# A change to a kernel

A Trainium2 kernel in raw Bass. Each change is traced through the code before it is run; then its result is given, and at the end why.

## The inputs

From the reference program:

~~~python
kernel_name = 'mk_xattn_seq_d1_seqx_r2_71ac46'
~~~

The reference program's inputs, by name, type and shape:

~~~text
x: float32 [16, 1024, 512]
ctx_1024: float32 [16, 64, 512]
mask_BxSxS2_ik1: int32 [16, 1024, 64]
L0_xattn_Wq: float32 [512, 1024]
L0_xattn_bq: float32 [1024]
L0_xattn_Wk: float32 [512, 1024]
L0_xattn_bk: float32 [1024]
L0_xattn_Wv: float32 [512, 1024]
L0_xattn_bv: float32 [1024]
L0_xattn_Wo: float32 [1024, 512]
L0_xattn_bo: float32 [512]
L0_xattn_gamma: float32 [512]
L0_xattn_beta: float32 [512]
~~~

## The kernel

This version passes the check below. Parts that the changes do not touch are left out, as marked.

~~~python
from contextlib import ExitStack
import concourse.bass as bass
from concourse import mybir
F32 = mybir.dt.float32
F16 = mybir.dt.float16
BF16 = mybir.dt.bfloat16
I32 = mybir.dt.int32
ALU = mybir.AluOpType
ACT = mybir.ActivationFunctionType
AX = mybir.AxisListType
P = 128
B, T, D = 16, 1024, 512
H, DK, NK = 16, 64, 64
HD = H * DK
HK = H * NK
DC = D // P
NP = HD // P
GB = 2
NG = B // GB
TT = 512
UB = T // TT
UNITS = GB * UB
NU = B * UB
TB = TT // P
KC = GB * NK
GT = NP * DC // 2
UT = NP * GB
QU = 4
FT = GT + UT
SBANKS, GBANKS, OBANKS, RBANKS = 2, 4, 4, 3
EARLY = NP // 2
W_SCALE, CTX_SCALE, X_SCALE = 64.0, 4.0, 4.0
K_SCALE, G_SCALE = 8.0, 16.0
V_SCALE, U_SCALE, P_SCALE = 32.0, 64.0, 1024.0
MASKED = -1.0e30
TINY, LN_EPS = 1e-15, 1e-5
COPIES = 3
def build(nc, xT, x, ctxT, maskT, wk, wqT, wv, wo, bk, bq, bv, bo, gamma, beta,
          sel_sum_d, sel_bc_d, part_d, out):
    scores_d = nc.dram_tensor("scores", (NU - UB, P, NP * TT), F32, kind="Internal").ap()
    u_d = nc.dram_tensor("u_halves", (B, P, NP * 2 * D), F16, kind="Internal").ap()
    with ExitStack() as ctx:
        def sb(name, shape, dt=F32, scope=ctx):
            return scope.enter_context(nc.sbuf_tensor(name, shape, dt))
        s32 = sb("s32", [P, 2, NP, TT])
        sel_sum, sel_bc = sb("sel_sum", [P, NP // 2, 32]), sb("sel_bc", [P, NP, 2, P], BF16)
        least = sb("least", [P, 1])
        score_max, key_max, neg_max = sb("score_max", [P, 1]), sb("key_max", [P, 1]), sb("neg_max", [P, 1])
        scores_phase(nc, xT, ctxT, maskT, wk, wqT, wv, wo, bk, bq, bv, sel_bc_d, scores_d, u_d,
                     s32, sel_bc, score_max, least)
        output_phase(nc, x, scores_d, u_d, bo, gamma, beta, sel_sum_d, part_d, out,
                     s32, sel_sum, sel_bc, score_max, least, key_max, neg_max)
def split_product(pe, out, lhs, rhs, first, last):
    (lhs_hi, lhs_lo), (rhs_hi, rhs_lo) = lhs, rhs
    pe.matmul(out, lhs_hi, rhs_hi, start=first, stop=False)
    pe.matmul(out, lhs_hi, rhs_lo, start=False, stop=False)
    return pe.matmul(out, lhs_lo, rhs_hi, start=False, stop=last)
def add_product(pe, out, lhs, rhs):
    (lhs_hi, lhs_lo), (rhs_hi, rhs_lo) = lhs, rhs
    pe.matmul(out, lhs_hi, rhs_hi, start=False, stop=False, skip_group_check=True)
    pe.matmul(out, lhs_hi, rhs_lo, start=False, stop=False, skip_group_check=True)
    return pe.matmul(out, lhs_lo, rhs_hi, start=False, stop=False, skip_group_check=True)
def project_heads(pe, banks, w_hi, w_lo, ctx_hi, ctx_lo, ready, pairs=range(NP)):
    for p in pairs:
        o = banks[p // 4][:, (p % 4) * KC:(p % 4 + 1) * KC]
        cols = slice(p * P, (p + 1) * P)
        for c in range(DC):
            mm = split_product(pe, o, (w_hi[:, c, cols], w_lo[:, c, cols]),
                               (ctx_hi[:, c, :], ctx_lo[:, c, :]), c == 0, c == DC - 1)
        if p % 4 == 3:
            mm.then_inc(ready, 1)
def rows_of(h):
    return slice(h * DK, (h + 1) * DK)
def of_head(kv, h, rows):
    return kv[rows_of(rows), :, :, h, :].rearrange("r p b k -> r (p b) k")
def projected(kv32, h):
    return kv32[rows_of(h), :, :].rearrange("r p (b k) -> r (p b) k", b=GB)
def split_heads(dve, kv_lo, kv_hi, kv32, scale, done):
    for h in range(2):
        dve.scalar_tensor_tensor(of_head(kv_lo, h, h), projected(kv32, h), scale, of_head(kv_hi, h, h),
                                 ALU.mult, ALU.subtract).then_inc(done, 1)
def fold_head_outputs(pe, bank, kv_hi, kv_lo, wo2, p, b):
    for k, half in enumerate((kv_hi, kv_lo)):
        for h in range(2):
            mm = pe.matmul(bank[rows_of(h), :], half[:, p, b, h, :], wo2[:, p, h, :],
                           start=(k == 0), stop=(k == 1), skip_group_check=True)
    return mm
def scores_phase(nc, xT, ctxT, maskT, wk, wqT, wv, wo, bk, bq, bv, sel_bc_d, scores_d, u_d,
                 s32, sel_bc, score_max, least):
    with ExitStack() as ctx:
        def sb(name, shape, dt=F32):
            return ctx.enter_context(nc.sbuf_tensor(name, shape, dt))
        def sem(name):
            return ctx.enter_context(nc.semaphore(name))
        def bank(name):
            return ctx.enter_context(nc.psum_tensor(name, [P, 512], F32))
# ... lines 97 to 134 left out
        def chunk(i):
            return weights[i // 4][i % 4]
        def weight_parts(i):
            c, w32_i = i % 4, staging(i)
            if i // 4 in (0, 2):
                hi, lo = (wk_hi, wk_lo) if i < 4 else (wv_hi, wv_lo)
                yield hi[:, c, :], lo[:, c, :], w32_i
            else:
                w2 = wq2 if i < 8 else wo2
                for h in range(2):
                    yield (*(w2[rows_of(rows), 2 * c:2 * c + 2, h, :] for rows in (h, 1 - h)),
                           w32_i[rows_of(h), :].rearrange("r (p d) -> r p d", p=2))
        def staging(i):
            if i < 8:
                return s32[:, i // 4, 2 * (i % 4):2 * (i % 4) + 2, :].rearrange("r p t -> r (p t)")
            return w32[:, i % 2, :]
        def w_loaded(i):
            return (w_in[i], 16) if i < 8 else (staged_in[i % 2], 16 * ((i - 8) // 2 + 1))
        split_behind = [{0: 8, 1: 9, 2: 10, 3: 11, 5: 12, 7: 13}, {1: 14, 3: 15}]
        quad_behind = [{}, {6: 0}, {1: 1, 4: 2, 7: 3}, {}]
        def u_tile(g, q, j):
            return g * FT + GT + QU * q + j, QU * q + j
        def u_half(q, j, half):
            return u_out[:, q % 2, j // 2, j % 2, half, :]
        block = ctx.enter_context(nc.Block())
        @block.sync
        def _(sp):
            def load_weight(i):
                if i >= 10:
                    sp.wait_ge(w_lo_done, i - 1)
                sp.dma_start(staging(i), chunk(i)).then_inc(w_loaded(i)[0], 16)
            def load_sel():
                sp.wait_ge(w_lo_done, 16)
                for i in range(2):
                    sp.dma_start(w32[:, i, :], sel_bc_d[i]).then_inc(w_loaded(16 + i)[0], 16)
            def load_ctx(g):
                sp.dma_start(ctx32[:, :, :], ctxT[:, :, bass.ds(g * KC, KC)].rearrange("c p k -> p c k"))\
                  .then_inc(ctx_in, 16)
            def load_x(n, b, u):
                sp.wait_ge(x_lo_done, n + 1)
                sp.dma_start(x32[:, u % 2, :, :],
                             xT[bass.ds(b, 1), :, :, (u % 2) * TT:(u % 2 + 1) * TT]
                             .rearrange("a c p t -> p (a c) t")).then_inc(x_in[u % 2], 16)
            def load_mask(b):
                sp.wait_ge(mask_ready, b + 1)
                for h in range(2):
                    sp.dma_start(mask32[h * NK:(h + 1) * NK, :],
                                 maskT[bass.ds(b, 1), :, :].rearrange("a k t -> (a k) t")).then_inc(mask_in, 16)
            def store_scores(n, u):
                sp.wait_ge(s_masked, (n + 2) * NP)
                sp.dma_start(scores_d[bass.ds(n, 1), :, :].rearrange("a p n -> p (a n)"),
                             s32[:, u % 2, :, :].rearrange("r p t -> r (p t)")).then_inc(s_stored[u % 2], 16)
            def store_u(g, q):
                for b in range(GB):
                    sp.wait_ge(f_lo_done, g * FT + GT + QU * q + 2 * (b + 1) + GBANKS)
                    sp.dma_start(u_d[bass.ds(g * GB + b, 1), :, 4 * q * D:4 * (q + 1) * D].rearrange("a p n -> p (a n)"),
                                 u_out[:, q % 2, b, :, :, :].rearrange("r p k d -> r (p k d)"))\
                      .then_inc(u_stored[q % 2], 16)
# ... lines 193 to 195 left out
            for half, w in enumerate((bk, bv)):
                sp.dma_start(bkv[:, half, :], w).then_inc(small_in, 16)
            sp.dma_start(bq32[:, :], bq).then_inc(small_in, 16)
            for i in range(8):
# ... lines 200 to 203 left out
            def group(g, first, last):
                if first:
                    load_weight(8)
                    load_weight(9)
                load_mask(g * GB + 1)
                if not last:
                    sp.wait_ge(ctx_lo_done, g + 1)
                    load_ctx(g + 1)
                for u in range(UNITS):
                    if not (last and u >= UNITS - 2):
                        load_x(g * UNITS + u + 2, g * GB + (u + 2) // UB, u)
                    if u == 2 and not last:
                        load_mask(g * GB + 2)
                    for i in {0: range(10, 14), 1: range(14, 16)}.get(u, ()) if first else ():
                        load_weight(i)
                    if first and u == 2:
                        load_sel()
                    if u == 1:
                        store_u(g, 0)
                    if u == 2:
                        store_u(g, 1)
                        store_u(g, 2)
                    if not (last and u >= UNITS - UB):
                        store_scores(g * UNITS + u, u)
                    if u == 2:
                        store_u(g, 3)
# ... lines 230 to 237 left out
        def _(pe):
            pe.sem_inc(s_summed, 2 * NP)
            def project_keys(g):
                pe.wait_ge(ctx_lo_done, g + 1)
                pe.wait_ge(kv32_done, 2 * g * NP)
                project_heads(pe, ps_k, wk_hi, wk_lo, ctx_hi, ctx_lo, kv_summed)
            def project_values(g, first):
                pe.wait_ge(c_ready, g + 1)
                if first:
                    pe.wait_ge(w_lo_done, 12)
                project_heads(pe, ps_k, wv_hi, wv_lo, ctx_hi, ctx_lo, kv_summed)
            def bias(g, pairs):
                for p in pairs:
                    for b in range(GB):
                        o = ps_k[0][:, 2 * (GB * p + b):2 * (GB * p + b) + 2]
                        for k, half in enumerate((kv_hi, kv_lo)):
                            mm = pe.matmul(o, half[:, p, b, :, :].rearrange("r h k -> r (h k)"), bq2[:, p, :],
                                           start=(k == 0), stop=(k == 1))
                if p == NP - 1:
                    mm.then_inc(c_summed, 1)
            def fold_q(g, p):
                if p == 0:
                    pe.wait_ge(kv_hi_done, 8 * g + 4)
                    pe.wait_ge(kv_lo_done, 4 * g + 2)
                for i in (2 * p, 2 * p + 1):
# ... lines 263 to 265 left out
                    for j in range(2):
                        cols = slice((2 * dp + j) * P, (2 * dp + j + 1) * P)
                        for h in range(2):
                            for k, half in enumerate((kv_hi, kv_lo)):
                                mm = pe.matmul(tile[:, j, :, h, :], wq2[:, p, h, cols], half[:, p, :, h, :],
                                               start=(k == 0), stop=(k == 1))
                    mm.then_inc(f_summed, 1)
            def fold_o(g, q, first):
                if q == 0:
                    pe.wait_ge(kv_hi_done, 8 * g + 8)
                    pe.wait_ge(kv_lo_done, 4 * g + 4)
                if first:
                    pe.wait_ge(w_lo_done, 13 + q)
                for j in range(QU):
                    i, f = u_tile(g, q, j)
                    pe.wait_ge(f_lo_done, i + 1)
                    fold_head_outputs(pe, ps_f[f % GBANKS], kv_hi, kv_lo, wo2, 2 * q + j % 2, j // 2)\
                        .then_inc(f_summed, 1)
            def scores(g, u, first):
                n, b = g * UNITS + u, u // UB
                pe.wait_ge(x_lo_done, n + 3)
                for p in range(NP):
                    if u == 0 and p < NP - EARLY:
                        fold_q(g, EARLY + p)
                    if u == 0:
                        pe.wait_ge(f_lo_done, g * FT + 2 * p + 2 + GBANKS)
                    pe.wait_ge(s_out, n * NP + p + 1)
                    for c in range(DC):
                        mm = split_product(pe, ps_s[p % SBANKS][:, :],
                                           (g_hi[:, p, c, b, :], g_lo[:, p, c, b, :]),
                                           (x_hi[:, u % 2, c, :], x_lo[:, u % 2, c, :]), c == 0, c == DC - 1)
                    mm.then_inc(s_summed, 1)
                    if p in quad_behind[u]:
                        fold_o(g, quad_behind[u][p], first)
            def group(g, first, last):
                for p in range(EARLY):
                    fold_q(g, p)
                    bias(g, (2 * p, 2 * p + 1))
                for u in range(UNITS):
                    scores(g, u, first)
                    if u == 0:
                        project_values(g, first)
                    if u == 2 and not last:
                        project_keys(g + 1)
# ... lines 310 to 319 left out
        def _(act):
            act.sem_inc(s_out, SBANKS)
            def split_weight(i):
                act.wait_ge(*w_loaded(i))
                for hi, _, w in weight_parts(i):
                    rounded = act.activation(hi, w, ACT.Copy, scale=W_SCALE)
                rounded.then_inc(w_hi_done, 1)
            def split_ctx(g):
                act.wait_ge(ctx_in, 16 * (g + 1))
                if not (isinstance(g, int) and g == 0):
                    act.wait_ge(kv_summed, 4 * g)
                act.activation(ctx_hi[:, :, :], ctx32[:, :, :], ACT.Copy, scale=CTX_SCALE).then_inc(ctx_hi_done, 1)
            def round_x(g, u):
                act.wait_ge(x_in[u % 2], g * (8 * UNITS) + 16 * (u // 2 + 1))
                act.wait_ge(s_summed, (g * UNITS + u + 1) * NP)
                act.activation(x_hi[:, u % 2, :, :], x32[:, u % 2, :, :], ACT.Copy, scale=X_SCALE)\
                   .then_inc(x_hi_done, 1)
            def kv_out(i, half):
                if not (isinstance(i, int) and i == 0):
                    act.wait_ge(kv_lo_done, 2 * i)
                for p in range(NP):
                    if p % 4 == 0:
                        act.wait_ge(kv_summed, 2 * i + p // 4 + 1)
                    act.activation(kv32[:, p, :], ps_k[p // 4][:, (p % 4) * KC:(p % 4 + 1) * KC], ACT.Identity,
                                   bias=bkv[:, half, p:p + 1], scale=1 / (W_SCALE * CTX_SCALE)).then_inc(kv32_done, 1)
            def round_kv(i, scale, other):
                if not other:
                    act.wait_ge(kv32_done, NP * (i + 1))
                for h in range(2):
                    rows = 1 - h if other else h
                    act.activation(of_head(kv_hi, h, rows), projected(kv32, h), ACT.Copy, scale=scale)\
                       .then_inc(kv_hi_done, 1)
            def round_g(g, p):
                if p == 0:
                    act.wait_ge(s_summed, (g * UNITS + 2) * NP)
                for i in (2 * p, 2 * p + 1):
                    dp = i % 2
                    act.wait_ge(f_summed, g * FT + i + 1)
                    act.activation(g_hi[:, p, 2 * dp:2 * dp + 2, :, :].rearrange("r c b k -> r (c b k)"),
                                   ps_f[i % GBANKS][:, :], ACT.Copy, scale=G_SCALE / (W_SCALE * K_SCALE))\
                       .then_inc(f_hi_done, 1)
            def round_u(g, q, first):
                if not (first and q < 2):
                    act.wait_ge(u_stored[q % 2], 32 * (2 * g + q // 2))
                for j in range(QU):
                    i, f = u_tile(g, q, j)
                    act.wait_ge(f_summed, i + 1)
                    act.activation(u_half(q, j, 0), ps_f[f % GBANKS][:, :], ACT.Copy,
                                   scale=U_SCALE / (W_SCALE * V_SCALE)).then_inc(f_hi_done, 1)
            def copy_sel(i):
                act.wait_ge(*w_loaded(16 + i))
                act.activation(sel_bc[:, 4 * i:4 * i + 4, :, :].rearrange("r p t k -> r (p t k)"),
                               w32[:, i, :], ACT.Copy)
            def scores_out(g, u, first, last):
# ... lines 374 to 384 left out
                for p in range(NP):
# ... lines 386 to 389 left out
                    act.activation(s32[:, u % 2, p, :], ps_s[p % SBANKS][:, :], ACT.Identity, bias=c_bias[:, k:k + 1],
                                   scale=1 / (G_SCALE * X_SCALE)).then_inc(s_out, 1)
                    if u == 1 and p < 2:
                        round_kv(2 * g + 1, V_SCALE, p == 1)
# ... lines 394 to 405 left out
            def group(g, first, last):
                for p in range(EARLY):
                    round_g(g, p)
                for u in range(UNITS):
                    scores_out(g, u, first, last)
# ... lines 411 to 426 left out
        def _(dve):
# ... lines 428 to 436 left out
            def split_weight(i):
                dve.wait_ge(w_hi_done, i + 1)
                for hi, lo, w in weight_parts(i):
                    split = dve.scalar_tensor_tensor(lo, w, W_SCALE, hi, ALU.mult, ALU.subtract)
                split.then_inc(w_lo_done, 1)
            def split_ctx(g):
                dve.wait_ge(ctx_hi_done, g + 1)
                dve.scalar_tensor_tensor(ctx_lo[:, :, :], ctx32[:, :, :], CTX_SCALE, ctx_hi[:, :, :],
                                         ALU.mult, ALU.subtract).then_inc(ctx_lo_done, 1)
            def split_x(g, u):
                dve.wait_ge(x_hi_done, g * UNITS + u + 1)
                dve.scalar_tensor_tensor(x_lo[:, u % 2, :, :], x32[:, u % 2, :, :], X_SCALE, x_hi[:, u % 2, :, :],
                                         ALU.mult, ALU.subtract).then_inc(x_lo_done, 1)
            def split_kv(i, scale):
                dve.wait_ge(kv_hi_done, 4 * i + 2)
                split_heads(dve, kv_lo, kv_hi, kv32, scale, kv_lo_done)
            def split_g(g, p):
                for i in (2 * p, 2 * p + 1):
                    dp = i % 2
                    at = lambda a: a[:, p, 2 * dp:2 * dp + 2, :, :].rearrange("r c b k -> r (c b k)")
                    dve.wait_ge(f_hi_done, g * FT + i + 1)
                    dve.scalar_tensor_tensor(at(g_lo), ps_f[i % GBANKS][:, :], G_SCALE / (W_SCALE * K_SCALE), at(g_hi),
                                             ALU.mult, ALU.subtract).then_inc(f_lo_done, 1)
            def split_u(g, q):
                for j in range(QU):
                    i, f = u_tile(g, q, j)
                    dve.wait_ge(f_hi_done, i + 1)
                    dve.scalar_tensor_tensor(u_half(q, j, 1), ps_f[f % GBANKS][:, :], U_SCALE / (W_SCALE * V_SCALE),
                                             u_half(q, j, 0), ALU.mult, ALU.subtract).then_inc(f_lo_done, 1)
            def bias(g):
                dve.wait_ge(c_summed, g + 1)
                dve.wait_ge(s_out, g * UNITS * NP + SBANKS)
                for h in range(2):
                    c = ps_k[0][rows_of(h), 0:2 * NP * GB].rearrange("r (n h) -> r n h", h=2)[:, :, h]
                    scaled = dve.tensor_scalar(c_bias[rows_of(h), :], c, 1 / (W_SCALE * K_SCALE), None, ALU.mult)
                scaled.then_inc(c_ready, 1)
            def mask(g, j):
                b = g * GB + j
                dve.wait_ge(mask_in, 32 * (b + 1))
                dve.tensor_scalar(mask_add[:, j % GB, :], mask32[:, :], -MASKED, MASKED, ALU.mult, ALU.add)\
                   .then_inc(mask_ready, 1)
                dve.wait_ge(mask_ready, b + 2)
                dve.tensor_reduce(mask_min[:, :], mask_add[:, j % GB, :], axis=AX.X, op=ALU.min).then_inc(least_steps, 1)
                dve.wait_ge(least_steps, 2 * b + 2)
                dve.tensor_tensor(least[:, :], least[:, :], mask_min[:, :], ALU.min).then_inc(least_steps, 1)
            def raise_max(k, p):
                dve.wait_ge(s_masked, k + NP)
                dve.wait_ge(max_steps, k + 2)
                dve.tensor_tensor(score_max[:, :], score_max[:, :], tile_max[:, (p + 1) % 2:(p + 1) % 2 + 1],
                                  ALU.max).then_inc(max_steps, 1)
            def mask_scores(g, u, first, last):
                n, j, t0 = g * UNITS + u, u // UB, (u % UB) * TT
                for p in range(NP):
                    if u == 0 and p < NP - EARLY:
                        split_g(g, EARLY + p)
                    dve.wait_ge(s_out, n * NP + p + 1 + SBANKS)
                    raise_max(n * NP + p, p)
                    dve.tensor_tensor_reduce(s32[:, u % 2, p, :], s32[:, u % 2, p, :], mask_add[:, j, t0:t0 + TT],
# ... lines 495 to 510 left out
            def group(g, first, last):
                for p in range(EARLY):
                    split_g(g, p)
                bias(g)
                for u in range(UNITS):
                    mask_scores(g, u, first, last)
            split_ctx(0)
            dve.wait_ge(bq_done, 2)
            for h in range(2):
                dve.scalar_tensor_tensor(bq2[rows_of(1 - h), :, h], bq32[rows_of(h), :], W_SCALE,
                                         bq2[rows_of(h), :, h], ALU.mult, ALU.subtract).then_inc(bq_done, 1)
            dve.wait_ge(zeroed, 1)
            for i in range(8):
# ... lines 524 to 526 left out
            mask(0, 0)
            group(0, True, False)
            with dve.Fori(1, NG - 1) as g:
                group(g, False, False)
            group(NG - 1, False, True)
            raise_max(NU * NP, NP)
def output_phase(nc, x, scores_d, u_d, bo, gamma, beta, sel_sum_d, part_d, out,
                 s32, sel_sum, sel_bc, score_max, least, key_max, neg_max):
    HT = TT // 2
    with ExitStack() as ctx:
        def sb(name, shape, dt=F32):
            return ctx.enter_context(nc.sbuf_tensor(name, shape, dt))
        def sem(name):
            return ctx.enter_context(nc.semaphore(name))
        def bank(name):
            return ctx.enter_context(nc.psum_tensor(name, [P, 512], F32))
        u2 = sb("u2", [P, 2, NP, 2, D], F16)
        p_hi, p_lo = sb("p_hi", [P, 2, NP, TT], F16), sb("p_lo", [P, 2, NP, TT], F16)
        y32 = sb("y32", [P, UNITS, TB, D])
        gamma_b, beta_b, bo_b = sb("gamma_b", [P, D]), sb("beta_b", [P, D]), sb("bo_b", [P, D])
        part = sb("part", [P, 2])
        den = sb("den", [P, HT])
        r_hi, r_mid, r_all = sb("r_hi", [P, HT], BF16), sb("r_mid", [P, HT], BF16), sb("r_all", [P, 2, HT], BF16)
        stats, mean_var = sb("stats", [P, TB, 6]), sb("mean_var", [P, TB, 2])
        var_eps, rstd, shift = sb("var_eps", [P, TB]), sb("rstd", [P, TB]), sb("shift", [P, TB])
        minus_half, ln_eps = sb("minus_half", [P, 1]), sb("ln_eps", [P, 1])
        ps_sum = bank("ps_sum")
        r32, rest = ps_sum[:, HT:2 * HT], ps_sum[:, 0:HT]
        ps_bc = [bank(f"ps_bc{i}") for i in range(RBANKS)]
        ps_o = [bank(f"ps_o{i}") for i in range(OBANKS)]
        sum_in, affine_in, consts_done = sem("sum_in"), sem("affine_in"), sem("consts_done")
        key_max_done, max_local, max_global, max_done = (sem(n) for n in (
            "key_max_done", "max_local", "max_global", "max_done"))
        s_in = [sem(f"s_in{i}") for i in range(2)]
        u_in = [sem(f"u_in{i}") for i in range(2)]
        x_in = [sem(f"xres_in{i}") for i in range(UNITS)]
        exp_done, e_summed = sem("exp_done"), sem("e_summed")
        den_done, r_done, r_hi_done = sem("den_done"), sem("r_done"), sem("r_hi_done")
        rest_done, r_mid_done, r_all_done = sem("rest_done"), sem("r_mid_done"), sem("r_all_done")
        r_spread, p_scaled = sem("r_spread"), sem("p_scaled")
        p_hi_done, p_lo_done = sem("p_hi_done"), sem("p_lo_done")
        o_written = sem("o_written")
        o_summed, y_added, mean_done = sem("o_summed"), sem("y_added"), sem("mean_done")
        eps_added, rstd_done, shift_done = sem("eps_added"), sem("rstd_done"), sem("shift_done")
        normed, scaled, shifted, bo_filled = sem("normed"), sem("scaled"), sem("shifted"), sem("bo_filled")
        y_stored = [sem(f"y_stored{i}") for i in range(UNITS)]
        spread_at = {(0, 2): 0, (0, 5): 1, (1, 0): 2, (1, 3): 3, (1, 6): 4, (2, 1): 5, (2, 4): 6, (2, 7): 7}
        sums_at = (1, 7)
        def tokens(a, b, u):
            t0 = (u % UB) * TT
            return a[bass.ds(b, 1), t0:t0 + TT, :].rearrange("a (n p) d -> p (a n) d", p=P)
        block = ctx.enter_context(nc.Block())
        @block.sync
        def _(sp):
            def load_scores(n, u):
                sp.wait_ge(p_scaled, (n - 1) * NP)
                sp.dma_start(s32[:, u % 2, :, :].rearrange("r p t -> r (p t)"),
                             scores_d[bass.ds(n - UB, 1), :, :].rearrange("a p n -> p (a n)"))\
                  .then_inc(s_in[u % 2], 16)
            def load_x(g, u):
                s = u % UNITS
                sp.wait_ge(y_stored[s], 16 * g + 16 * (u // UNITS) + 16)
                sp.dma_start(y32[:, s, :, :], tokens(x, g * GB + u // UB, u)).then_inc(x_in[s], 16)
            def load_u(half, place):
                sp.dma_start(u2[:, half, :, :, :].rearrange("r p k d -> r (p k d)"),
                             u_d[bass.ds(place, 1), :, :].rearrange("a p n -> p (a n)")).then_inc(u_in[half], 16)
            def store_y(g, u):
                sp.wait_ge(shifted, (g * UNITS + u + 1) * TB)
                sp.dma_start(tokens(out, g * GB + u // UB, u % UNITS), y32[:, u % UNITS, :, :])\
                  .then_inc(y_stored[u % UNITS], 16)
            for i in range(UNITS):
                sp.sem_inc(y_stored[i], 16)
            sp.dma_start(sel_sum[:, :, :], sel_sum_d).then_inc(sum_in, 16)
            sp.dma_start(part[:, :], part_d).then_inc(sum_in, 16)
            load_u(0, B - 1)
            for to, of in ((gamma_b, gamma), (beta_b, beta), (bo_b, bo)):
                sp.dma_start(to[:, :], of.rearrange("(a d) -> a d", a=1).to_broadcast([P, D])).then_inc(affine_in, 16)
            load_x(0, 0)
            load_x(0, 1)
            def group(g, first, last):
                for u in range(UNITS):
                    if not (last and u >= UNITS - 2):
                        load_scores(g * UNITS + u + 2, u)
                        load_x(g, u + 2)
                    if u % UB == 0 and not (last and u == UB):
                        if not (first and u == 0):
                            sp.wait_ge(o_summed, (g * UNITS + u) * TB + 2 * TB)
                        load_u(1 - u // UB, g * GB + u // UB)
                    if not (first and u == 0):
                        store_y(g, u - 1)
            group(0, True, False)
            with sp.Fori(1, NG - 1) as g:
                group(g, False, False)
            group(NG - 1, False, True)
            for t in range(TB):
                sp.wait_ge(shifted, NU * TB - TB + t + 1)
                sp.dma_start(tokens(out, B - 1, UNITS - 1)[:, t, :], y32[:, UNITS - 1, t, :])\
                  .then_inc(y_stored[UNITS - 1], 16)
            for i in range(UNITS - 1):
                sp.wait_ge(y_stored[i], 16 + 16 * NG)
            sp.wait_ge(y_stored[UNITS - 1], 16 + 16 * (NG - 1 + TB))
        @block.tensor
        def _(pe):
            pe.sem_inc(o_summed, 2 * TB)
            def sums(n, s):
                if not (isinstance(n, int) and n == 0):
                    pe.wait_ge(r_all_done, n)
                for i in range(4):
                    if i % 2 == 0:
                        pe.wait_ge(exp_done, 2 * n + i // 2 + 1)
                    for q in range(4):
                        th, p = q // 2, 4 * (q % 2) + i
                        mm = pe.matmul(ps_sum[32 * q:32 * q + 32, 0:HT], sel_sum[:, i, :],
                                       s32[:, s, p, th * HT:(th + 1) * HT],
                                       start=(i == 0), stop=(i == 3), skip_group_check=True)
                mm.then_inc(e_summed, 1)
            def spread(n, s, p):
                if p == 0:
                    pe.wait_ge(r_all_done, n + 1)
                pe.wait_ge(p_lo_done, n * NP + (p + 1 if p >= RBANKS else (2, 3, 1)[p]))
                for th in range(2):
                    mm = pe.matmul(ps_bc[p % RBANKS][:, th * HT:(th + 1) * HT], sel_bc[:, p, th, :], r_all[:, s, :],
                                   start=True, stop=True)
                mm.then_inc(r_spread, 1)
            def unit(g, u, last):
                n, s, b = g * UNITS + u, u % 2, u // UB
                more, more2 = not (last and u == UNITS - 1), not (last and u >= UNITS - 2)
                if u % UB == 0:
                    pe.wait_ge(u_in[b], 16 * g + 16)
                for t in range(TB):
                    pe.wait_ge(bo_filled, n * TB + t + 1)
                    for p in range(NP):
                        if more and (t, p) in spread_at:
                            spread(n + 1, 1 - s, spread_at[t, p])
                        if more2 and (t, p) == sums_at:
                            sums(n + 2, s)
                        if t == 0:
                            pe.wait_ge(p_lo_done, n * NP + p + 1 + RBANKS)
                        cols = slice(t * P, (t + 1) * P)
                        mm = add_product(pe, ps_o[t % OBANKS][:, :], (p_hi[:, s, p, cols], p_lo[:, s, p, cols]),
                                         (u2[:, b, p, 0, :], u2[:, b, p, 1, :]))
                    mm.then_inc(o_summed, 1)
            def group(g, last):
                for u in range(UNITS):
                    unit(g, u, last)
            for o in ps_o:
                mm = pe.matmul(o[:, :], sel_bc[:, 0, 0, :], sel_bc[:, 0:2, :, :].rearrange("r p t k -> r (p t k)"),
                               start=True, stop=True)
            mm.then_inc(o_written, 1)
            pe.wait_ge(sum_in, 32)
            sums(0, 0)
            for p in range(NP):
                spread(0, 0, p)
            sums(1, 1)
            with pe.Fori(0, NG - 1) as g:
                group(g, False)
            group(NG - 1, True)
        @block.scalar
        def _(act):
            def exps(n, u, half):
                if not isinstance(n, int) or n >= UB:
                    act.wait_ge(s_in[u % 2], 8 * n - 8 * (u % 2))
                e = s32[:, u % 2, :, :].rearrange("r (a b) t -> r a b t", a=2)[:, :, 2 * half:2 * half + 2, :]
                act.activation(e, e, ACT.Exp, bias=neg_max[:, 0:1]).then_inc(exp_done, 1)
            def r_first(n):
                act.wait_ge(r_done, n + 1)
                act.activation(r_hi[:, :], r32, ACT.Copy).then_inc(r_hi_done, 1)
            def r_second(n):
                act.wait_ge(rest_done, n + 1)
                act.activation(r_mid[:, :], rest, ACT.Copy).then_inc(r_mid_done, 1)
            def round_p(n, s, p):
                if p == 0:
                    act.wait_ge(o_summed, TB * n + TB)
                act.wait_ge(p_scaled, n * NP + p + 1)
                act.activation(p_hi[:, s, p, :], ps_bc[p % RBANKS][:, :], ACT.Copy).then_inc(p_hi_done, 1)
            def fill(n, t):
                act.wait_ge(y_added, n * TB + t + 1)
                act.activation(ps_o[t % OBANKS][:, :], bo_b[:, :], ACT.Copy, scale=P_SCALE * U_SCALE).then_inc(bo_filled, 1)
            def norm(g, u, t):
                act.wait_ge(shift_done, (g * UNITS + u) * TB + t + 1)
                y = y32[:, u, t, :]
                act.activation(y, y, ACT.Identity, bias=shift[:, t:t + 1], scale=rstd[:, t:t + 1]).then_inc(normed, 1)
            def group(g, last):
                for u in range(UNITS):
                    n, s = g * UNITS + u, (u + 1) % 2
                    more, more2 = not (last and u == UNITS - 1), not (last and u >= UNITS - 2)
                    halves = lambda *ps: [round_p(n + 1, s, p) for p in ps] if more else None
                    halves(0, 1)
                    if more2:
                        exps(n + 2, u, 0)
                    halves(2)
                    if more2:
                        exps(n + 2, u, 1)
                    halves(3)
                    if more:
                        fill(n + 1, 0)
                    norm(g, u, 0)
                    halves(4, 5)
                    if more2:
                        r_first(n + 2)
                    if more:
                        fill(n + 1, 1)
                    norm(g, u, 1)
                    halves(6)
                    if more2:
                        r_second(n + 2)
                    halves(7)
                    if more:
                        fill(n + 1, 2)
                    norm(g, u, 2)
                    if more:
                        fill(n + 1, 3)
                    norm(g, u, 3)
            act.wait_ge(max_done, 1)
            exps(0, 0, 0)
            exps(0, 0, 1)
            exps(1, 1, 0)
            exps(1, 1, 1)
            r_first(0)
            r_second(0)
            act.wait_ge(affine_in, 48)
            act.wait_ge(o_written, 1)
            for p in range(NP):
                round_p(0, 0, p)
                if p % 2 == 1:
                    fill(0, p // 2)
            r_first(1)
            r_second(1)
            with act.Fori(0, NG - 1) as g:
                group(g, False)
            group(NG - 1, True)
        @block.vector
        def _(dve):
            dve.sem_inc(p_lo_done, RBANKS)
            dve.sem_inc(y_added, OBANKS)
            def invert(n):
                dve.wait_ge(e_summed, n + 1)
                dve.tensor_scalar(den[:, :], ps_sum[:, 0:HT], TINY, None, ALU.add).then_inc(den_done, 1)
                dve.wait_ge(den_done, n + 1)
                dve.reciprocal(r32, den[:, :]).then_inc(r_done, 1)
            def second_part(n):
                dve.wait_ge(r_hi_done, n + 1)
                dve.scalar_tensor_tensor(rest, r_hi[:, :], part[:, 0:1], r32, ALU.mult, ALU.add)\
                   .then_inc(rest_done, 1)
            def third_part(n, s):
                dve.wait_ge(r_mid_done, n + 1)
                if not (isinstance(n, int) and n < 2):
                    dve.wait_ge(r_spread, (n - 1) * NP)
                dve.scalar_tensor_tensor(r_all[:, s, :], r_mid[:, :], part[:, 1:2], rest, ALU.mult, ALU.add)\
                   .then_inc(r_all_done, 1)
            def scale_p(n, s, p):
                dve.wait_ge(r_spread, n * NP + p + 1)
                spread = ps_bc[p % RBANKS][:, :]
                dve.tensor_tensor(spread, s32[:, s, p, :], spread, ALU.mult).then_inc(p_scaled, 1)
            def split_p(n, s, p):
                dve.wait_ge(p_hi_done, n * NP + p + 1)
                dve.tensor_tensor(p_lo[:, s, p, :], ps_bc[p % RBANKS][:, :], p_hi[:, s, p, :], ALU.subtract)\
                   .then_inc(p_lo_done, 1)
            def residual(g, u, t):
                n = g * UNITS + u
                k = n * TB + t
                if t == 0:
                    dve.wait_ge(x_in[u], 16 * g + 16)
                dve.wait_ge(o_summed, k + 1 + 2 * TB)
                y = y32[:, u, t, :]
                dve.scalar_tensor_tensor(y, ps_o[t % OBANKS][:, :], 1 / (P_SCALE * U_SCALE), y, ALU.mult, ALU.add)\
                   .then_inc(y_added, 1)
                dve.wait_ge(y_added, k + 1 + OBANKS)
                dve.bn_stats(stats[:, t, :], y)
                dve.drain()
                dve.bn_aggr(mean_var[:, t, :], stats[:, t, :]).then_inc(mean_done, 1)
            def shift_of(g, u, t):
                k = (g * UNITS + u) * TB + t + 1
                dve.wait_ge(rstd_done, k)
                dve.tensor_scalar(shift[:, t:t + 1], mean_var[:, t, 0:1], rstd[:, t:t + 1], -1.0, ALU.mult, ALU.mult)\
                   .then_inc(shift_done, 1)
            def group(g, last):
                for u in range(UNITS):
                    n, s = g * UNITS + u + 1, (u + 1) % 2
                    more, more2 = not (last and u == UNITS - 1), not (last and u >= UNITS - 2)
                    scale = lambda p: scale_p(n, s, p) if more else None
                    split = lambda p: split_p(n, s, p) if more else None
                    scale(0)
                    scale(1)
                    split(0)
                    scale(2)
                    split(1)
                    residual(g, u, 0)
                    scale(3)
                    split(2)
                    shift_of(g, u, 0)
                    scale(4)
                    split(3)
                    if more2:
                        invert(n + 1)
                    residual(g, u, 1)
                    scale(5)
                    split(4)
                    shift_of(g, u, 1)
                    scale(6)
                    split(5)
                    if more2:
                        second_part(n + 1)
                    scale(7)
                    split(6)
                    residual(g, u, 2)
                    if more2:
                        third_part(n + 1, 1 - s)
                    split(7)
                    shift_of(g, u, 2)
                    residual(g, u, 3)
                    shift_of(g, u, 3)
            dve.tensor_scalar(key_max[:, :], least[:, :], -1.0, MASKED, ALU.mult, ALU.add).then_inc(key_max_done, 1)
            dve.wait_ge(key_max_done, 1)
            dve.tensor_tensor(score_max[:, :], score_max[:, :], key_max[:, :], ALU.max).then_inc(max_local, 1)
            dve.wait_ge(max_global, 1)
            dve.tensor_scalar(neg_max[:, :], key_max[:, :], -1.0, None, ALU.mult).then_inc(max_done, 1)
            dve.wait_ge(sum_in, 32)
            invert(0)
            second_part(0)
            third_part(0, 0)
            for p in range(NP):
                scale_p(0, 0, p)
                if p > 0:
                    split_p(0, 0, p - 1)
            split_p(0, 0, NP - 1)
            invert(1)
            second_part(1)
            third_part(1, 1)
            with dve.Fori(0, NG - 1) as g:
                group(g, False)
            group(NG - 1, True)
        @block.gpsimd
        def _(pool):
            pool.wait_ge(max_local, 1)
            pool.partition_all_reduce(key_max[:, :], score_max[:, :], P, bass.bass_isa.ReduceOp.max)\
                .then_inc(max_global, 1)
            pool.memset(minus_half[:, :], -0.5).then_inc(consts_done, 1)
            pool.memset(ln_eps[:, :], LN_EPS).then_inc(consts_done, 1)
            pool.wait_ge(consts_done, 2)
            pool.wait_ge(affine_in, 48)
            def inv_std(g, u, t):
                k = (g * UNITS + u) * TB + t + 1
                pool.wait_ge(mean_done, k)
                pool.tensor_tensor(var_eps[:, t:t + 1], mean_var[:, t, 1:2], ln_eps[:, :], ALU.add)\
                    .then_inc(eps_added, 1)
                pool.wait_ge(eps_added, k)
                pool.tensor_tensor(rstd[:, t:t + 1], var_eps[:, t:t + 1], minus_half[:, :], ALU.pow)\
                    .then_inc(rstd_done, 1)
            def affine(g, u, t):
                k = (g * UNITS + u) * TB + t + 1
                y = y32[:, u, t, :]
                pool.wait_ge(normed, k)
                pool.tensor_tensor(y, y, gamma_b[:, :], ALU.mult).then_inc(scaled, 1)
                pool.wait_ge(scaled, k)
                pool.tensor_tensor(y, y, beta_b[:, :], ALU.add).then_inc(shifted, 1)
            def group(g):
                for u in range(UNITS):
                    for t in range(TB):
                        inv_std(g, u, t)
                        affine(g, u, t)
            with pool.Fori(0, NG) as g:
                group(g)
def kernel(**inputs):
# ... lines 891 to 894 left out
    def columns(v):
        return v.reshape(-1, P).T
    sel_sum = np.zeros((P, NP // 2, 32), np.float32)
    sel_bc = np.zeros((P, NP, 2, P), np.float32)
# ... lines 899 to 925 left out
    for name, v in arrays.items():
        arrays[name] = v = np.ascontiguousarray(v)
        aps[name] = nc.dram_tensor(name + "_in", v.shape, mybir.dt.from_np(v.dtype), kind="ExternalInput").ap()
    out = nc.dram_tensor("out", (B, T, D), F32, kind="ExternalOutput").ap()
# ... lines 930 to 934 left out
~~~

## The check

Each version is built for the chip and then run in the instruction-level simulator with its race detector on. The run must end, and the outputs must be finite and agree with the reference within bounds. A version can fail by a data race, a semaphore race, a deadlock, NaN or inf, wrong values, a read of memory that it has not written, or a refusal by the build. The simulator fills memory that was never written with NaN and refuses most reads of bytes that still belong to an earlier tile. The race detector takes semaphore waits and drains, with what follows from them, as order. Queue order serves between TensorE's matmuls and transposes, except in the row-tile case below; on another engine it does not order a compute instruction's write after an earlier compute instruction's read, whatever the distance. It also counts as data races, when nothing orders them, two engines on one PSUM bank and 32-partition quadrant, reads included; two matmuls from different row tiles of one tiling mode into one bank and quadrant; and two Pool instructions in which different Q7 cores both read or both write the same 16 partitions, the cores being counted from each operand's start partition. A wait on an engine's compute instruction covers its earlier compute instructions. Most reads of SBUF or PSUM bytes last written under another tensor's name are refused, padding included.

## Change 1, to the kernel above

~~~diff
--- before.py
+++ after.py
@@ -27,7 +27,7 @@
 UT = NP * GB
 QU = 4
 FT = GT + UT
-SBANKS, GBANKS, OBANKS, RBANKS = 2, 4, 4, 3
+SBANKS, GBANKS, OBANKS, RBANKS = 2, 4, 3, 4
 EARLY = NP // 2
 W_SCALE, CTX_SCALE, X_SCALE = 64.0, 4.0, 4.0
 K_SCALE, G_SCALE = 8.0, 16.0
@@ -563,15 +563,21 @@
         exp_done, e_summed = sem("exp_done"), sem("e_summed")
         den_done, r_done, r_hi_done = sem("den_done"), sem("r_done"), sem("r_hi_done")
         rest_done, r_mid_done, r_all_done = sem("rest_done"), sem("r_mid_done"), sem("r_all_done")
-        r_spread, p_scaled = sem("r_spread"), sem("p_scaled")
+        r_halves, r_spread, p_scaled = sem("r_halves"), sem("r_spread"), sem("p_scaled")
         p_hi_done, p_lo_done = sem("p_hi_done"), sem("p_lo_done")
         o_written = sem("o_written")
         o_summed, y_added, mean_done = sem("o_summed"), sem("y_added"), sem("mean_done")
         eps_added, rstd_done, shift_done = sem("eps_added"), sem("rstd_done"), sem("shift_done")
         normed, scaled, shifted, bo_filled = sem("normed"), sem("scaled"), sem("shifted"), sem("bo_filled")
         y_stored = [sem(f"y_stored{i}") for i in range(UNITS)]
-        spread_at = {(0, 2): 0, (0, 5): 1, (1, 0): 2, (1, 3): 3, (1, 6): 4, (2, 1): 5, (2, 4): 6, (2, 7): 7}
-        sums_at = (1, 7)
+        spread_at = {(0, 2): 0, (2, 0): 1}
+        sums_at = (1, 5)
+        order = (0, 1, 4, 5, 2, 3, 6, 7)
+        def o_bank(u, t):
+            k = u * TB + t
+            return ps_o[1 if k == UNITS * TB - 1 else k % OBANKS]
+        def o_since(u, t):
+            return {0: 4, 1: 2, 2: 4, UNITS * TB - 1: 2}.get((u * TB + t) % (UNITS * TB), OBANKS)
         def tokens(a, b, u):
             t0 = (u % UB) * TT
             return a[bass.ds(b, 1), t0:t0 + TT, :].rearrange("a (n p) d -> p (a n) d", p=P)
@@ -640,14 +646,21 @@
                                        s32[:, s, p, th * HT:(th + 1) * HT],
                                        start=(i == 0), stop=(i == 3), skip_group_check=True)
                 mm.then_inc(e_summed, 1)
-            def spread(n, s, p):
-                if p == 0:
+            def spread(n, s, half):
+                if half == 0:
                     pe.wait_ge(r_all_done, n + 1)
-                pe.wait_ge(p_lo_done, n * NP + (p + 1 if p >= RBANKS else (2, 3, 1)[p]))
-                for th in range(2):
-                    mm = pe.matmul(ps_bc[p % RBANKS][:, th * HT:(th + 1) * HT], sel_bc[:, p, th, :], r_all[:, s, :],
-                                   start=True, stop=True)
-                mm.then_inc(r_spread, 1)
+                pe.wait_ge(p_lo_done, n * NP + half * RBANKS + RBANKS)
+                for k in range(2):
+                    if k == 1:
+                        pe.wait_ge(r_halves, 2 * n + half + 1)
+                    for j in range(RBANKS):
+                        p, th = order[half * RBANKS + j], (j + k) % 2
+                        q = 2 * th + p // 4
+                        mm = pe.matmul(ps_bc[j][:, th * HT:(th + 1) * HT], sel_bc[32 * q:32 * q + 32, p, th, :],
+                                       r_all[32 * q:32 * q + 32, s, :], start=True, stop=True, skip_group_check=True)
+                    if k == 0:
+                        mm.then_inc(r_halves, 1)
+                mm.then_inc(r_spread, RBANKS)
             def unit(g, u, last):
                 n, s, b = g * UNITS + u, u % 2, u // UB
                 more, more2 = not (last and u == UNITS - 1), not (last and u >= UNITS - 2)
@@ -655,15 +668,15 @@
                     pe.wait_ge(u_in[b], 16 * g + 16)
                 for t in range(TB):
                     pe.wait_ge(bo_filled, n * TB + t + 1)
-                    for p in range(NP):
-                        if more and (t, p) in spread_at:
-                            spread(n + 1, 1 - s, spread_at[t, p])
-                        if more2 and (t, p) == sums_at:
+                    for i, p in enumerate(order):
+                        if more2 and (t, i) == sums_at:
                             sums(n + 2, s)
+                        if more and (t, i) in spread_at:
+                            spread(n + 1, 1 - s, spread_at[t, i])
                         if t == 0:
-                            pe.wait_ge(p_lo_done, n * NP + p + 1 + RBANKS)
+                            pe.wait_ge(p_lo_done, n * NP + i + 1 + RBANKS)
                         cols = slice(t * P, (t + 1) * P)
-                        mm = add_product(pe, ps_o[t % OBANKS][:, :], (p_hi[:, s, p, cols], p_lo[:, s, p, cols]),
+                        mm = add_product(pe, o_bank(u, t)[:, :], (p_hi[:, s, p, cols], p_lo[:, s, p, cols]),
                                          (u2[:, b, p, 0, :], u2[:, b, p, 1, :]))
                     mm.then_inc(o_summed, 1)
             def group(g, last):
@@ -675,8 +688,8 @@
             mm.then_inc(o_written, 1)
             pe.wait_ge(sum_in, 32)
             sums(0, 0)
-            for p in range(NP):
-                spread(0, 0, p)
+            for half in range(2):
+                spread(0, 0, half)
             sums(1, 1)
             with pe.Fori(0, NG - 1) as g:
                 group(g, False)
@@ -694,14 +707,14 @@
             def r_second(n):
                 act.wait_ge(rest_done, n + 1)
                 act.activation(r_mid[:, :], rest, ACT.Copy).then_inc(r_mid_done, 1)
-            def round_p(n, s, p):
-                if p == 0:
+            def round_p(n, s, i):
+                if i == 0:
                     act.wait_ge(o_summed, TB * n + TB)
-                act.wait_ge(p_scaled, n * NP + p + 1)
-                act.activation(p_hi[:, s, p, :], ps_bc[p % RBANKS][:, :], ACT.Copy).then_inc(p_hi_done, 1)
-            def fill(n, t):
-                act.wait_ge(y_added, n * TB + t + 1)
-                act.activation(ps_o[t % OBANKS][:, :], bo_b[:, :], ACT.Copy, scale=P_SCALE * U_SCALE).then_inc(bo_filled, 1)
+                act.wait_ge(p_scaled, n * NP + i + 1)
+                act.activation(p_hi[:, s, order[i], :], ps_bc[i % RBANKS][:, :], ACT.Copy).then_inc(p_hi_done, 1)
+            def fill(n, u, t):
+                act.wait_ge(y_added, n * TB + t + 1 + TB - o_since(u % UNITS, t))
+                act.activation(o_bank(u % UNITS, t)[:, :], bo_b[:, :], ACT.Copy, scale=P_SCALE * U_SCALE).then_inc(bo_filled, 1)
             def norm(g, u, t):
                 act.wait_ge(shift_done, (g * UNITS + u) * TB + t + 1)
                 y = y32[:, u, t, :]
@@ -718,24 +731,28 @@
                     if more2:
                         exps(n + 2, u, 1)
                     halves(3)
-                    if more:
-                        fill(n + 1, 0)
+                    if u < UNITS - 1:
+                        fill(n, u, 3)
                     norm(g, u, 0)
                     halves(4, 5)
                     if more2:
                         r_first(n + 2)
+                    if u == UNITS - 1:
+                        fill(n, u, 3)
                     if more:
-                        fill(n + 1, 1)
+                        fill(n + 1, u + 1, 0)
                     norm(g, u, 1)
                     halves(6)
                     if more2:
                         r_second(n + 2)
                     halves(7)
+                    if u < UNITS - 1:
+                        fill(n + 1, u + 1, 1)
+                    norm(g, u, 2)
+                    if u == UNITS - 1 and more:
+                        fill(n + 1, u + 1, 1)
                     if more:
-                        fill(n + 1, 2)
-                    norm(g, u, 2)
-                    if more:
-                        fill(n + 1, 3)
+                        fill(n + 1, u + 1, 2)
                     norm(g, u, 3)
             act.wait_ge(max_done, 1)
             exps(0, 0, 0)
@@ -748,8 +765,8 @@
             act.wait_ge(o_written, 1)
             for p in range(NP):
                 round_p(0, 0, p)
-                if p % 2 == 1:
-                    fill(0, p // 2)
+                if p % 2 == 1 and p < 2 * OBANKS:
+                    fill(0, 0, p // 2)
             r_first(1)
             r_second(1)
             with act.Fori(0, NG - 1) as g:
@@ -758,7 +775,7 @@
         @block.vector
         def _(dve):
             dve.sem_inc(p_lo_done, RBANKS)
-            dve.sem_inc(y_added, OBANKS)
+            dve.sem_inc(y_added, TB)
             def invert(n):
                 dve.wait_ge(e_summed, n + 1)
                 dve.tensor_scalar(den[:, :], ps_sum[:, 0:HT], TINY, None, ALU.add).then_inc(den_done, 1)
@@ -774,13 +791,14 @@
                     dve.wait_ge(r_spread, (n - 1) * NP)
                 dve.scalar_tensor_tensor(r_all[:, s, :], r_mid[:, :], part[:, 1:2], rest, ALU.mult, ALU.add)\
                    .then_inc(r_all_done, 1)
-            def scale_p(n, s, p):
-                dve.wait_ge(r_spread, n * NP + p + 1)
-                spread = ps_bc[p % RBANKS][:, :]
-                dve.tensor_tensor(spread, s32[:, s, p, :], spread, ALU.mult).then_inc(p_scaled, 1)
-            def split_p(n, s, p):
-                dve.wait_ge(p_hi_done, n * NP + p + 1)
-                dve.tensor_tensor(p_lo[:, s, p, :], ps_bc[p % RBANKS][:, :], p_hi[:, s, p, :], ALU.subtract)\
+            def scale_p(n, s, i):
+                dve.wait_ge(r_spread, n * NP + i + 1)
+                spread = ps_bc[i % RBANKS][:, :]
+                dve.tensor_tensor(spread, s32[:, s, order[i], :], spread, ALU.mult).then_inc(p_scaled, 1)
+            def split_p(n, s, i):
+                dve.wait_ge(p_hi_done, n * NP + i + 1)
+                p = order[i]
+                dve.tensor_tensor(p_lo[:, s, p, :], ps_bc[i % RBANKS][:, :], p_hi[:, s, p, :], ALU.subtract)\
                    .then_inc(p_lo_done, 1)
             def residual(g, u, t):
                 n = g * UNITS + u
@@ -789,9 +807,9 @@
                     dve.wait_ge(x_in[u], 16 * g + 16)
                 dve.wait_ge(o_summed, k + 1 + 2 * TB)
                 y = y32[:, u, t, :]
-                dve.scalar_tensor_tensor(y, ps_o[t % OBANKS][:, :], 1 / (P_SCALE * U_SCALE), y, ALU.mult, ALU.add)\
+                dve.scalar_tensor_tensor(y, o_bank(u, t)[:, :], 1 / (P_SCALE * U_SCALE), y, ALU.mult, ALU.add)\
                    .then_inc(y_added, 1)
-                dve.wait_ge(y_added, k + 1 + OBANKS)
+                dve.wait_ge(y_added, k + 1 + TB)
                 dve.bn_stats(stats[:, t, :], y)
                 dve.drain()
                 dve.bn_aggr(mean_var[:, t, :], stats[:, t, :]).then_inc(mean_done, 1)
@@ -811,28 +829,28 @@
                     split(0)
                     scale(2)
                     split(1)
-                    residual(g, u, 0)
                     scale(3)
                     split(2)
+                    residual(g, u, 0)
+                    split(3)
                     shift_of(g, u, 0)
-                    scale(4)
-                    split(3)
                     if more2:
                         invert(n + 1)
+                    scale(4)
+                    scale(5)
                     residual(g, u, 1)
-                    scale(5)
                     split(4)
-                    shift_of(g, u, 1)
+                    if more2:
+                        second_part(n + 1)
                     scale(6)
                     split(5)
-                    if more2:
-                        second_part(n + 1)
                     scale(7)
                     split(6)
-                    residual(g, u, 2)
+                    shift_of(g, u, 1)
                     if more2:
                         third_part(n + 1, 1 - s)
                     split(7)
+                    residual(g, u, 2)
                     shift_of(g, u, 2)
                     residual(g, u, 3)
                     shift_of(g, u, 3)
@@ -845,11 +863,12 @@
             invert(0)
             second_part(0)
             third_part(0, 0)
-            for p in range(NP):
-                scale_p(0, 0, p)
-                if p > 0:
-                    split_p(0, 0, p - 1)
-            split_p(0, 0, NP - 1)
+            for half in range(2):
+                for i in range(half * RBANKS, (half + 1) * RBANKS):
+                    scale_p(0, 0, i)
+                    if i % RBANKS > 0:
+                        split_p(0, 0, i - 1)
+                split_p(0, 0, i)
             invert(1)
             second_part(1)
             third_part(1, 1)
~~~

### Trace

1. Hunks, in order.
 - Constants: `OBANKS` 4→3, `RBANKS` 3→4.
 - Names: new semaphore `r_halves`; new `spread_at`, `sums_at`, `order`, `o_bank`, `o_since`.
 - PE: `spread` becomes two halves of four banks built from 32-row matmuls; `unit` walks `order`, picks `o_bank` and moves the sums; the prologue makes two spread calls.
 - ACT: `round_p` indexes by position; `fill` gets new waits and places; the prologue does three fills.
 - DVE: `y_added` is seeded with `TB`; `scale_p` and `split_p` index by position; `residual` uses `o_bank`; the order inside `group` changes; the prologue runs by halves.

2. PSUM space: one `ps_sum`, four `ps_bc` and three `ps_o` make eight banks, as 1+3+4 did. It fits.

3. Could the row-tiled spread make two row tiles collide in one bank? Half 0 has p = 0, 1, 4, 5.
 - At k=0, th = 0, 1, 0, 1 gives q = 0, 2, 1, 3, each into its own bank.
 - At k=1, bank 0 gets q=2 and bank 1 gets q=0.
 - Between them stands `pe.wait_ge(r_halves, 2 * n + half + 1)`, met by the last k=0 matmul, whose completion covers the earlier ones.
 The next half enters the same banks only after `p_lo_done`. No conflict remains.

4. Do the 32 rows hold the right values? `sums` puts th = q//2 and p = 4*(q%2)+i on partitions 32q and up, so q = 2*th + p//4 matches the new slice. The filling of `sel_bc` is in omitted lines, but this layout is the one `sums` implies. Each half-bank product is a single `start=True` matmul. A second `start=True` clears bits, not data, as the Trainium skill's PSUM page states, so the first half stays.

5. `mm.then_inc(r_spread, RBANKS)` adds 4 on a matmul. The skill's overview says compute semaphores go by 1, yet it is not clear that this is a refusal; the kernel's `sem_inc` calls already add larger amounts. This leaves a small doubt. The counts fit: after half 0 of unit n the value is 8n+4, and `scale_p` for i=3 waits 8n+4.

6. `p_lo_done` is seeded with 4. `spread(n, s, half)` waits 8n+4*half+4, meaning 8n+4*half splits are done, so all four banks are free. For n=0 and half 0 that is 4, the seed. For half 1 it is 8, after splits 0 to 3. The prologue's `split_p(0, 0, i)` inside the half loop supplies those.

7. Output banks: k = 0..15 gives 0,1,2,0,1,2,…,0 (k=12), 1 (13), 2 (14), then 1 (15). The next group's k=0 last used bank 0 four tiles back, k=1 last used bank 1 two back, and k=2 last used bank 2 four back. k=15 last used bank 1 two back; the rest are three back. `o_since` returns exactly these. With `y_added` seeded 4, residual K leaves 4+K+1, and `fill` waits K+5-since, which is residual K-since. The first fills wait 1, 4 and 3, all met by the seed. Fill order is K=0,1,2 in the prologue, then (n,3), (n+1,0), (n+1,1), (n+1,2), matching `bo_filled`. Accumulation bits are set on all three banks by the `o_written` matmuls and no other matmul clears them.

8. The queue orders must now be played against each other for the first trip, g=0, u=0, where DVE has n=1 and ACT works on unit 1's rounds.
 - PE t=0: fill 0 is present and spread(1, half 0) runs at i=2 because `r_all_done` reaches 2.
 - DVE: scale 0, 1, split 0, scale 2, split 1, scale 3, split 2, residual 0, split 3, shift 0.
 - ACT: rounds 0, 1, exps, round 2, exps, round 3, `fill(n, u, 3)` (needs residual 0), norm 0 (needs shift 0). Round 3 precedes norm 0, so split 3 ahead of shift 0 closes.
 - PE t=1, i=5: sums(2), whose exps are issued; DVE's `invert(2)` is served.
 - PE t=2, i=0: half 1 needs `p_lo_done` 16, that is split 3 of unit 1, already passed.

9. Continuing on DVE: scale 4, scale 5, residual 1, split 4, `second_part`, scale 6, split 5, scale 7, split 6, `shift_of(g, u, 1)`. On ACT: rounds 4 and 5, `r_first`, `fill(n + 1, u + 1, 0)` (K=4, needs residual 1, available), `norm(g, u, 1)`, then `halves(6)`.
 Is shift 1 reachable before norm 1 blocks ACT? `norm` has `act.wait_ge(shift_done, (g * UNITS + u) * TB + t + 1)`, which is 2. `shift_done` stands at 1 from shift 0; its only increment is in `shift_of`. The second one sits behind `split(6)` on DVE's in-order queue.
 `split_p` has `dve.wait_ge(p_hi_done, n * NP + i + 1)` = 8+6+1 = 15. `p_hi_done` is incremented only by `round_p`: 8 in the prologue plus rounds 0 to 5 of unit 1 gives 14. The fifteenth is `halves(6)`, behind `norm(g, u, 1)` on ACT.

10. Can anything break that cycle? Neither semaphore has a seed in the fully printed output phase; only `p_lo_done`, `y_added`, `o_summed` and `y_stored` are seeded. In the version before, `shift_of(g, u, 1)` stood right after `split(4)`, ahead of `split(6)`. The change moves it past `split(6)` while ACT keeps norm 1 ahead of `halves(6)`. With more=True at u=0 both the split and the round are real. DVE waits for ACT and ACT waits for DVE, with no dependence on timing.

11. Remaining places. `third_part` still waits `(n - 1) * NP` on `r_spread`, which covers the last reader of its `r_all` slot. `sums` still waits `r_all_done`. The later residuals 2 and 3 come behind the blocked point. No race was found ahead of it.

12. Ranking: the ACT/DVE cycle is certain on every schedule and comes in the first unit of the output phase. The increment by 4 is only a slight doubt about refusal. The forecast is a hang, with DVE at split 6 waiting `p_hi_done` ≥ 15 and ACT at norm 1 waiting `shift_done` ≥ 2.

Verdict before the run: it deadlocks (chance of passing: 3 in 100).

### Result

The version deadlocked.

~~~text
DeadlockException: Deadlock detected!
simulate(): machine quiescent with 9 timeline(s) still parked — deadlock:
  Core 0: DVE waits for ACT, ACT waits for DVE.
  The program has branches, so an instruction said to be still to come may never run.
  Core 0: DVE is stuck at I-7269 (TensorTensor, kernel.py:801): p_hi_done (Sem168) is 14 and must be >= 15. ACT I-6691 (Activation, kernel.py:714) adds 1 on each pass of its loop, and ACT is stuck in that loop at I-6741; 55 more instructions would add to it.
  Core 0: ACT is stuck at I-6741 (Activation, kernel.py:721): shift_done (Sem176) is 1 and must be >= 2. DVE I-7229 (TensorScalarPtr, kernel.py:819) adds 1 on each pass of its loop, and DVE is stuck in that loop at I-7269; 31 more instructions would add to it.
  Core 0: PE is stuck at I-8203 (FusedRegOps, just before kernel.py:659): r_all_done (Sem164) is 2 and must be >= 3. DVE I-7276 (TensorScalarPtr, kernel.py:792) would add 1, but comes 4 instructions after I-7269, where DVE is stuck; 5 more instructions would add to it.
  Core 0: SP is stuck at I-5083 (DMACopy, kernel.py:601): shifted (Sem179) is 1 and must be >= 4. PL I-7943 (TensorTensor, kernel.py:901) adds 1 on each pass of its loop, and PL is stuck in that loop at I-7951; 15 more instructions would add to it.
  Core 0: PL is
~~~

## Trying a fix

Steps 9 and 10 found it: DVE's `split(6)` sees `p_hi_done` at 14 of 15, and ACT's norm 1 sees `shift_done` at 1 of 2. `shift_of(g, u, 1)` must precede `split(6)`; swapping these two keeps the rest of the new order.

~~~diff
--- before.py
+++ after.py
@@ -846,6 +846,6 @@
                     split(5)
                     scale(7)
+                    shift_of(g, u, 1)
                     split(6)
-                    shift_of(g, u, 1)
                     if more2:
                         third_part(n + 1, 1 - s)
~~~

Shift 1 then needs only residual 1 and Pool's `inv_std` 1, which follows norm 0; ACT issues norm 0 before rounds 4 and 5. Norm 1 therefore frees round 6, then `split(6)`, `r_second` and `third_part`. The remaining risk is what the hang hid: the late fills at `u == UNITS - 1`, the three output banks across the loop edge, and the left-out filling of `sel_bc`. The printed counts close for these, so a pass is likely. Chance of passing: 88 in 100.

The patched version passed the check.

The pass confirms that swapping the two calls clears the cycle and that nothing hidden behind it fails in the simulator; the patched version was not run on a chip. The patch cures the fault and adds no wait. It gives up only `split(6)` being issued before DVE waits for Pool's `rstd_done`. Any place from `residual(g, u, 1)` to `split(6)` would serve by the printed code.

## Why change 1 failed

The deciding rule is that each of the two queues issues in order and a wait stops all behind it. The Trainium skill's PSUM page calls the ScalarE and VectorE queues strict FIFO, and its page on debugging hangs lists an unsatisfiable set of semaphore waits as a cause. Before the change `shift_of(g, u, 1)` stood right after `split(4)`, which protected these lines. A chip would therefore hang as well (not run).

The trace in hindsight. The forecast was right. Step 9 decided it by playing the ACT and DVE orders against each other, and step 10 closed the escape by listing the seeds. The result settles the doubt of step 5: the build accepted `mm.then_inc(r_spread, RBANKS)`, and the patched version keeps it, so no refusal hid there; that says nothing of the chip. Step 4 rested partly on the left-out filling of `sel_bc`; the patched version's pass bears out the layout within the simulator.

To carry over. When a change reorders calls on one in-order engine while another engine's order fixes who feeds whom, play the queues together, with any further engine that feeds them, over each kind of pass. Check that no wait's increment is queued behind an instruction that itself needs that wait to pass, directly or through another engine. Here `shift_of` stood behind the `split_p` that needs `round_p`, and `round_p` stood behind the `norm` that needs `shift_of`.
